# A change to a kernel

A Trainium2 kernel in raw Bass. Each change is traced through the code before it is run; then its result is given, and at the end why.

## The inputs

From the reference program:

~~~python
kernel_name = 'mk_gnn_resnorm_d1_gnn_r32_4e9b6c'
_drawn_inputs = setup_inputs
def setup_inputs(seed: int=0):
    np.random.seed(seed)
    _w = jnp.asarray
    def _rec_inputs():
        import jax
        import jax.numpy as jnp
        _gk = jax.random.key(seed)
        x = -0.000202 + 1 * jax.random.normal(jax.random.fold_in(_gk, 1), (3125, 128), jnp.float32)
        _s = jax.random.randint(jax.random.fold_in(_gk, 2), (25000,), 0, 3125, jnp.int32)
        _d = jax.random.randint(jax.random.fold_in(_gk, 3), (25000,), 0, 3125, jnp.int32)
        _loop = jnp.arange(3125, dtype=jnp.int32)
        src = jnp.concatenate([_s, _d, _loop])
        dst = jnp.concatenate([_d, _s, _loop])
        _o = jnp.argsort(dst, stable=True)
        src = src[_o]
        dst = dst[_o]
        edge_attr_128 = -8.513e-05 + 0.999844 * jax.random.normal(jax.random.fold_in(_gk, 12), (53125, 128), jnp.float32)
        return (x, src, dst, edge_attr_128)
    x, src, dst, edge_attr_128 = _rec_inputs()
    def _L0_gnn_setup():
        import jax, jax.numpy as jnp
        import numpy as np
        N_NODES = 50000
        N_EDGES = 20000
        EMB = 128
        BN_EPS = 1e-05
        key = jax.random.key(seed)
        ks = jax.random.split(key, 8)
        node_feat = jax.random.normal(ks[0], (N_NODES, EMB), dtype=jnp.float32)
        edge_feat = jax.random.normal(ks[1], (N_EDGES, EMB), dtype=jnp.float32)
        src = jax.random.randint(ks[2], (N_EDGES,), 0, N_NODES, dtype=jnp.int64)
        dst = jax.random.randint(ks[3], (N_EDGES,), 0, N_NODES, dtype=jnp.int64)
        eps = jnp.zeros((1,), dtype=jnp.float32)
        W1 = jax.random.normal(ks[4], (EMB, 2 * EMB), dtype=jnp.float32) * (1.0 / np.sqrt(EMB))
        b1 = jnp.zeros((2 * EMB,), dtype=jnp.float32)
        gamma = jnp.ones((2 * EMB,), dtype=jnp.float32)
        beta = jnp.zeros((2 * EMB,), dtype=jnp.float32)
        W2 = jax.random.normal(ks[5], (2 * EMB, EMB), dtype=jnp.float32) * (1.0 / np.sqrt(2 * EMB))
        b2 = jnp.zeros((EMB,), dtype=jnp.float32)
        return {'node_feat': node_feat, 'edge_feat': edge_feat, 'src': src, 'dst': dst, 'eps': eps, 'W1': W1, 'b1': b1, 'gamma': gamma, 'beta': beta, 'W2': W2, 'b2': b2}
    _L0_gnn_all = _L0_gnn_setup()
    _L0_gnn_in = {k: v for k, v in _L0_gnn_all.items() if k in ('eps', 'W1', 'b1', 'gamma', 'beta', 'W2', 'b2')}
    del _L0_gnn_all
    return {'x': x, 'src': src, 'dst': dst, 'edge_attr_128': edge_attr_128, 'L0_gnn_eps': _L0_gnn_in['eps'], 'L0_gnn_W1': _L0_gnn_in['W1'], 'L0_gnn_b1': _L0_gnn_in['b1'], 'L0_gnn_gamma': _L0_gnn_in['gamma'], 'L0_gnn_beta': _L0_gnn_in['beta'], 'L0_gnn_W2': _L0_gnn_in['W2'], 'L0_gnn_b2': _L0_gnn_in['b2']}
def setup_inputs(seed=0):
    import zlib
    import numpy as np
    out = dict(_drawn_inputs(seed))
    spreads = {'L0_gnn_b1': (0.0, 0.1),
     'L0_gnn_gamma': (1.0, 0.2),
     'L0_gnn_beta': (0.0, 0.1),
     'L0_gnn_b2': (0.0, 0.1)}
    factors = {}
    for name, (base, spread) in spreads.items():
        noise = np.random.default_rng([zlib.crc32(name.encode()), seed]).standard_normal(out[name].shape)
        drawn = base * np.exp(spread * noise) if base else spread * noise
        out[name] = jnp.asarray(drawn.astype(out[name].dtype))
    for name, factor in factors.items():
        out[name] = (out[name] * factor).astype(out[name].dtype)
    return out
~~~

## The kernel

This version passes the check below. Parts that the changes do not touch are left out, as marked.

~~~python
from contextlib import ExitStack
import concourse.bass as bass
from concourse import mybir
ALU = mybir.AluOpType
ACT = mybir.ActivationFunctionType
AX_X = mybir.AxisListType.X
F32 = mybir.dt.float32
F16 = mybir.dt.float16
BF16 = mybir.dt.bfloat16
I32 = mybir.dt.int32
P = 128
BANK = 512
LN_EPS = 1e-5
BN_EPS = 1e-5
ROWS = 2
GROUP = P * ROWS
WIN = 20
WIN_A = 12
FROM_B = 4
WIN_B = WIN - FROM_B
GROUPS_C = 156
BLOCKS_C = (10, 26, 31, 31, 30, 20, 8)
CHUNK = 2
CHUNKS = 4
SLOTS = 7
BATCH = 4
BATCHES = 3
CARRY = 8
RING_K = 6
AHEAD = 3
BANKS_C = 3
ACC = 3
SUMS = 5
BANKS_S = 3
LAG = 2
SETTLE = 2
MARGIN = 36
SPARE = 72
LOADS = 16
PAD = 8192
PARTS = 3
SPREAD = 4
X_RATE = 3
LATE = 14
BATCHES_G = 2
def gnn_layer(nc, x, src, dst, edge, eps, w1, b1, gamma, beta, w2, b2, out):
    N, D = x.shape
    E = src.shape[0]
    H = w1.shape[1]
    HH = H // P
    NT = -(-N // P)
    NL = N - (NT - 1) * P
    NB = -(-N // BANK)
    Q = -(-E // (2 * GROUP))
    QW = 2 * GROUP
    QL = E - (Q - 1) * QW
    QB = 16 * (Q // 16)
    G = 2 * Q
    GL = E - (G - 1) * GROUP
    T = G * ROWS
    GC = GROUPS_C
    NG = G - GC
    QC = GC // 2
    HJ = 2 * ROWS
    F = len(BLOCKS_C)
    ENDS = [sum(BLOCKS_C[:f + 1]) for f in range(F)]
    def nominal(g):
        return g * GROUP * N // E
    STARTS = [0] + [2 * ((nominal(g) - MARGIN) // 2) for g in ENDS[:-1]]
    CNT = 2 * -(-(nominal(GC - 1) + 1 + MARGIN + WIN) // 2)
    SIZES = [hi - lo for lo, hi in zip(STARTS, STARTS[1:] + [CNT])]
    KEYS_A = NT * WIN_A
    KEYS_B = NT * WIN_B
    KEYS = NT * WIN
    def in_window(w):
        return (w + 1) * NG // G > w * NG // G
    C_AT = [w for w in range(G) if not in_window(w)]
    G_AT = [w for w in range(G) if in_window(w)]
    C_OF = {w: m for m, w in enumerate(C_AT)}
    G_OF = {w: n for n, w in enumerate(G_AT)}
    READY = [C_AT[g - 1] + SETTLE for g in ENDS[:-1]] + [G]
    UNITS = NT * PARTS
    def units(w):
        for f in range(F - 1):
            if READY[f] <= w < READY[f + 1]:
                n, i = READY[f + 1] - READY[f], w - READY[f]
                return f, UNITS * i // n, UNITS * (i + 1) // n
        return 0, 0, 0
    EARLY = STARTS[-1] // BANK
    KB = -(-GC // CARRY)
    assert D == P and H == HH * P and 0 < GL and Q <= P and QW - QL <= GL and GC % 2 == 0 and ENDS[-1] == GC
    assert KEYS <= BANK and max(SIZES) <= BANK and C_AT[0] == 0 and G_AT[-1] == G - 1 and GC % CHUNK == 0
    assert NG > SLOTS and 4 * (NB - 1) + 1 == NT
    def width(b):
        return min(BANK, N - b * BANK)
    def rows_of(t):
        return NL if t == NT - 1 else P
    x_main = x[0:(NT - 1) * P, :].rearrange("(t p) d -> p t d", p=P)
    out_v = out[0:(NT - 1) * P, :].rearrange("(t p) d -> p t d", p=P)
    with ExitStack() as ctx:
        def sb(name, shape, dt=F32):
            return ctx.enter_context(nc.sbuf_tensor(name, shape, dt))
        def sem(name):
            return ctx.enter_context(nc.semaphore(name))
        big = sb("big", [P, NT * CNT // 2])
        at = [0]
        def part(n):
            v = big[:, at[0]:at[0] + n]
            at[0] += n
            assert at[0] <= NT * CNT // 2
            return v
        cnt = big[:, :].bitcast(F16).rearrange("p (t n) -> p t n", t=NT)
        hT = part(HH * N).rearrange("p (h n) -> p h n", h=HH)
        oN = part(NT * D).rearrange("p (t d) -> p t d", d=D)
        hit_all = part(NB * BANK).rearrange("p (b n) -> p b n", b=NB)
        msg = part(ROWS * D).rearrange("p (j d) -> p j d", d=D)
        grow = part(ROWS * D).rearrange("p (j d) -> p j d", d=D)
        iota_b = part(BANK)
        zeros = part(P)
        dcol = part(T)
        src_all = part(T).bitcast(I32)
        rl = part(2 * BANK).rearrange("p (a n) -> p a n", a=2)
        bst = part(HH * NB * 6).rearrange("p (h b s) -> p h b s", h=HH, b=NB)
        lst = part(NT * 6).rearrange("p (t s) -> p t s", s=6)
        lag = part(NT * 2).rearrange("p (t s) -> p t s", s=2)
        lsd, lrs, lnb = (part(NT) for _ in range(3))
        at[0] = 0
        relq, keyq, loq, srcf, dstf = (part(QW)[0:Q, :] for _ in range(5))
        hiq = part(QW)[0:Q, :].bitcast(I32)
        carryq, nextq = (part(GROUP)[0:QC, :] for _ in range(2))
        xN = sb("xN", [P, NT, D])
        xp = sb("xp", [P, NT, PARTS, D], BF16)
        aggT = sb("aggT", [P, N + WIN])
        w1_sb = sb("w1_sb", [P, H])
        w2_sb = sb("w2_sb", [P, HH, D])
        col = sb("col", [P, 3, HH])
        row = sb("row", [1, D + 1])
        ones = sb("ones", [P, P])
        ident = sb("ident", [P, P])
        iota_w = sb("iota_w", [P, BATCH * ROWS, WIN])
        iota_k = sb("iota_k", [P, KEYS_B + FROM_B], F16)
        iota_c = sb("iota_c", [P, CARRY, NT])
        pads = sb("pads", [P, ROWS])
        b2e = sb("b2e", [P, D + 1])
        rows = sb("rows", [P, 2, QW + 2])
        dstq = rows[0:Q, 0, 0:QW + 1].bitcast(I32)
        srcq = rows[0:Q, 1, 0:QW].bitcast(I32)
        xr = rows[:, :, 0:QW].rearrange("p a (t d) -> p a t d", d=D)
        firsts = sb("firsts", [1, G], I32)
        most = sb("most", [Q, HJ])
        least = sb("least", [Q, HJ])
        top = sb("top", [Q, HJ])
        bottom = sb("bottom", [Q, HJ])
        gap = sb("gap", [Q, 2])
        spot = sb("spot", [Q, 2])
        away = sb("away", [Q, 2])
        TESTS = 20
        over = sb("over", [Q, TESTS + 2])
        wide = sb("wide", [P, 1], I32)
        rel = sb("rel", [P, T])
        key = sb("key", [P, GC * ROWS, 2], F16)
        lo = sb("lo", [P, GC * ROWS, 2], F16)
        carry = sb("carry", [P, GC])
        srci = sb("srci", [P, NG * ROWS], I32)
        idx = sb("idx", [P, ROWS], I32)
        ebuf = sb("ebuf", [P, CHUNKS, CHUNK, ROWS * D])
        egat = sb("egat", [P, SLOTS, ROWS * D])
        hit_c = sb("hit_c", [P, BATCHES, BATCH * ROWS, WIN])
        hit_g = sb("hit_g", [P, BATCHES_G, BATCH * ROWS, WIN])
        hit_k = sb("hit_k", [P, RING_K, KEYS_A + KEYS_B], F16)
        hit_l = sb("hit_l", [P, RING_K, ROWS, P], F16)
        hit_n = sb("hit_n", [P, 2, CARRY, NT], F16)
        tick = sb("tick", [P, 2])
        bag = sb("bag", [P, HH, 2])
        sd = sb("sd", [P, HH])
        rsd = sb("rsd", [P, HH])
        scl = sb("scl", [P, HH])
        ms = sb("ms", [P, HH])
        sft = sb("sft", [P, HH])
        epsc = sb("epsc", [P, 2])
        warm = sb("warm", [1, 1])
        ps = ctx.enter_context(nc.psum_tensor("ps", [P, 8, BANK], F32))
        dst_loaded = sem("dst_loaded")
        src_loaded = sem("src_loaded")
        firsts_loaded = sem("firsts_loaded")
        x_loaded = sem("x_loaded")
        x_padded = sem("x_padded")
        row_loaded = sem("row_loaded")
        weights_loaded = sem("weights_loaded")
        tail_loaded = sem("tail_loaded")
        constants_made = sem("constants_made")
        ident_made = sem("ident_made")
        bounds_made = sem("bounds_made")
        rel_rows_made = sem("rel_rows_made")
        key_rows_made = sem("key_rows_made")
        carry_rows_made = sem("carry_rows_made")
        place_rows_made = sem("place_rows_made")
        src_rows_made = sem("src_rows_made")
        tests_made = sem("tests_made")
        worst_found = sem("worst_found")
        worst_shared = sem("worst_shared")
        rel_turned = sem("rel_turned")
        src_turned = sem("src_turned")
        lo_turned = sem("lo_turned")
        key_turned = sem("key_turned")
        carry_turned = sem("carry_turned")
        slots_made = sem("slots_made")
        lo_made = sem("lo_made")
        b2_shared = sem("b2_shared")
        b2_ready = sem("b2_ready")
        path_known = sem("path_known")
        x_turned = sem("x_turned")
        x_scaled = sem("x_scaled")
        x_rest_made = sem("x_rest_made")
        x_first_made = sem("x_first_made")
        x_middle_made = sem("x_middle_made")
        x_last_made = sem("x_last_made")
        x_b2_added = sem("x_b2_added")
        spare_zeroed = sem("spare_zeroed")
        chunk_hits_made = sem("chunk_hits_made")
        slot_hits_made = sem("slot_hits_made")
        key_hits_made = sem("key_hits_made")
        carry_hits_made = sem("carry_hits_made")
        window_summed = sem("window_summed")
        window_added = sem("window_added")
        counts_made = sem("counts_made")
        counts_stored = sem("counts_stored")
        sums_complete = sem("sums_complete")
        block_multiplied = sem("block_multiplied")
        block_added = sem("block_added")
        gen_rows_made = sem("gen_rows_made")
        gen_sources_made = sem("gen_sources_made")
        gen_rows_turned = sem("gen_rows_turned")
        gen_columns_made = sem("gen_columns_made")
        gen_iota_made = sem("gen_iota_made")
        gen_zeros_made = sem("gen_zeros_made")
        gen_edges_loaded = sem("gen_edges_loaded")
        gather_released = sem("gather_released")
        gen_rows_gathered = sem("gen_rows_gathered")
        gen_indices_staged = sem("gen_indices_staged")
        gen_messages_made = sem("gen_messages_made")
        gen_hits_made = sem("gen_hits_made")
        gen_products_made = sem("gen_products_made")
        hidden_made = sem("hidden_made")
        hidden_stored = sem("hidden_stored")
        hidden_stats_made = sem("hidden_stats_made")
        hidden_moments_made = sem("hidden_moments_made")
        deviation_made = sem("deviation_made")
        scale_steps = sem("scale_steps")
        table_warmed = sem("table_warmed")
        relu_half0_made = sem("relu_half0_made")
        half1_scaled = sem("half1_scaled")
        relu_half1_made = sem("relu_half1_made")
        rows_made = sem("rows_made")
        row_stats_made = sem("row_stats_made")
        row_moments_made = sem("row_moments_made")
        row_deviations_made = sem("row_deviations_made")
        row_inverses_made = sem("row_inverses_made")
        row_shifts_made = sem("row_shifts_made")
        rows_normalised = sem("rows_normalised")
        rows_written = sem("rows_written")
        slot_gathered = [sem(f"slot_gathered{k}") for k in range(SLOTS)]
        chunk_loaded = [sem(f"chunk_loaded{a}") for a in range(CHUNKS)]
        slot_loaded = [sem(f"slot_loaded{k}") for k in range(SLOTS)]
        def upper(v):
            return v.bitcast(BF16).rearrange("p t (d two) -> p t d two", two=2)[:, :, :, 1]
        block = ctx.enter_context(nc.Block())
        edge_g = edge[0:(G - 1) * GROUP, :].rearrange("(g p j) d -> p g (j d)", p=P, j=ROWS)
        tail_r = GL // ROWS
        tail_v = edge[(G - 1) * GROUP:(G - 1) * GROUP + tail_r * ROWS, :].rearrange("(p j) d -> p (j d)", j=ROWS)
        tail_1 = edge[E - 1:E, :]
        k_tail = (NG - 1) % SLOTS
        def pieces(b):
            return 4 * b, min(4 * b + 4, NT)
        def columns_of(g):
            return max(0, nominal(g) - MARGIN) // BANK, min(N - 1, nominal(g) + MARGIN + WIN) // BANK
        early_g = columns_of(GC)[0]
        X_ORDER = [0] + [b for i in range(NB) for b in (early_g + i, 1 + i) if (b < NB if b >= early_g else b == 1 + i)]
        X_ORDER = list(dict.fromkeys(X_ORDER))
        X_TILES = [(i, t) for i, b in enumerate(X_ORDER) for t in range(*pieces(b))]
        @block.sync
        def _(sp):
            sp.dma_start(dstq[0:QB, 0:QW], dst[0:QB * QW].rearrange("(q c) -> q c", c=QW)).then_inc(dst_loaded, 16)
            sp.dma_start(dstq[QB:Q - 1, 0:QW],
                         dst[QB * QW:(Q - 1) * QW].rearrange("(q c) -> q c", c=QW)).then_inc(dst_loaded, 16)
            sp.dma_start(dstq[Q - 1:Q, 0:QL], dst[(Q - 1) * QW:E].unsqueeze(0)).then_inc(dst_loaded, 16)
            sp.dma_start(dstq[Q - 1:Q, QL:QW], dst[E - (QW - QL):E].unsqueeze(0)).then_inc(dst_loaded, 16)
            sp.dma_start(xN[:, 0:NT - 1, :], x_main).then_inc(x_loaded, 16)
            sp.wait_ge(x_padded, 1)
            sp.dma_start(xN[0:NL, NT - 1, :], x[(NT - 1) * P:N, :]).then_inc(x_loaded, 16)
            def chunk(c):
                sp.dma_start(ebuf[:, c % CHUNKS, :, :],
                             edge_g[:, c * CHUNK:(c + 1) * CHUNK, :]).then_inc(chunk_loaded[c % CHUNKS], 16)
            def slot(n):
                k = n % SLOTS
                if n < NG - 1:
                    sp.dma_start(egat[:, k, :], edge_g[:, GC + n, :]).then_inc(slot_loaded[k], 16)
                else:
                    sp.dma_start(egat[tail_r:tail_r + 1, k, 0:D], tail_1).then_inc(tail_loaded, 16)
                    sp.dma_start(egat[0:tail_r, k, :], tail_v).then_inc(tail_loaded, 16)
                    sp.wait_ge(tail_loaded, 32)
                    sp.sem_inc(slot_loaded[k], 16)
            for n in range(SLOTS):
                slot(n)
                if n < CHUNKS:
                    chunk(n)
            sp.wait_ge(path_known, 1)
            flag = sp.value_load(wide[0:1, 0:1], min_val=0, max_val=1)
            with sp.If(flag != 0):
                def group(g):
                    sp.dma_start(ebuf[:, 0, 0, :], edge_g[:, g, :]).then_inc(gen_edges_loaded, 16)
                for a in range(CHUNKS):
                    sp.wait_ge(chunk_loaded[a], 16)
                for k in range(SLOTS):
                    sp.wait_ge(slot_loaded[k], 16)
                group(0)
                with sp.Fori(1, G - 1) as g:
                    sp.wait_ge(gen_messages_made, g * 2)
                    group(g)
                sp.wait_ge(gen_messages_made, (G - 1) * 2)
                sp.dma_start(ebuf[tail_r:tail_r + 1, 0, 0, 0:D], tail_1).then_inc(tail_loaded, 16)
                sp.wait_ge(tail_loaded, 16)
                sp.dma_start(ebuf[0:tail_r, 0, 0, :], tail_v).then_inc(gen_edges_loaded, 16)
            with sp.Else():
                for w in range(G):
                    if w in G_OF:
                        if G_OF[w] + SLOTS < NG:
                            sp.wait_ge(window_summed, w + 1)
                            slot(G_OF[w] + SLOTS)
                    elif C_OF[w] % CHUNK == CHUNK - 1 and C_OF[w] // CHUNK + CHUNKS < GC // CHUNK:
                        sp.wait_ge(window_summed, w + 1)
                        chunk(C_OF[w] // CHUNK + CHUNKS)
            for b in range(NB):
                t0, t1 = pieces(b)
                sp.wait_ge(rows_normalised, t1)
                if t1 < NT:
                    sp.dma_start(out_v[:, t0:t1, :], oN[:, t0:t1, :]).then_inc(rows_written, 16)
                else:
                    sp.dma_start(out[(NT - 1) * P:N, :], oN[0:NL, NT - 1, :]).then_inc(rows_written, 16)
            sp.wait_ge(rows_written, 16 * NB)
        @block.gpsimd
        def _(pool):
            nc.gpsimd.memset(xN[:, NT - 1, :], 0.0).then_inc(x_padded, 1)
            nc.gpsimd.iota(ident[:, :], [[1, P]], base=0, channel_multiplier=-1,
                           allow_small_or_imprecise_dtypes=True).then_inc(constants_made, 1)
            nc.gpsimd.memset(ones[:, :], 1.0).then_inc(constants_made, 1)
            nc.gpsimd.iota(spot[:, :], [[1, 2]], base=0, channel_multiplier=2,
                           allow_small_or_imprecise_dtypes=True).then_inc(constants_made, 1)
            nc.gpsimd.iota(pads[:, :], [[1, ROWS]], base=0, channel_multiplier=ROWS,
                           allow_small_or_imprecise_dtypes=True).then_inc(constants_made, 1)
            nc.gpsimd.iota(iota_w[:, :, :], [[0, BATCH * ROWS], [1, WIN]], base=0, channel_multiplier=0,
                           allow_small_or_imprecise_dtypes=True).then_inc(constants_made, 1)
            nc.gpsimd.iota(iota_k[:, :], [[1, KEYS_B + FROM_B]], base=0, channel_multiplier=0,
                           allow_small_or_imprecise_dtypes=True).then_inc(constants_made, 1)
            nc.gpsimd.iota(iota_c[:, :, :], [[0, CARRY], [1, NT]], base=1, channel_multiplier=0,
                           allow_small_or_imprecise_dtypes=True).then_inc(constants_made, 1)
            pool.wait_ge(path_known, 1)
            flag = pool.value_load(wide[0:1, 0:1], min_val=0, max_val=1)
            def gather(to, ix, op=ALU.bypass):
                pool.sem_inc(gather_released, 1)
                return nc.gpsimd.indirect_dma_start(to, None, x[:, :], bass.IndirectOffsetOnAxis(ap=ix, axis=0),
                                                    compute_op=op)
            with pool.If(flag != 0):
                nc.gpsimd.iota(iota_b, [[1, BANK]], base=0, channel_multiplier=0,
                               allow_small_or_imprecise_dtypes=True).then_inc(gen_iota_made, 1)
                pool.wait_ge(gen_sources_made, 1)
                with pool.Fori(0, G) as g:
                    pool.wait_ge(gen_messages_made, g * 2)
                    nc.gpsimd.tensor_copy(idx[:, 0:ROWS],
                                          src_all[:, bass.ds(g * ROWS, ROWS)]).then_inc(gen_indices_staged, 1)
                    pool.wait_ge(gen_indices_staged, g + 1)
                    for j in range(ROWS):
                        gather(grow[:, j, :], idx[:, j:j + 1]).then_inc(gen_rows_gathered, 16)
                    pool.wait_ge(gen_rows_gathered, g * 32 + 32)
            with pool.Else():
                for n in range(NG):
                    k = n % SLOTS
                    pool.wait_ge(slot_loaded[k], 16 * (n // SLOTS) + 16)
                    for j in range(ROWS):
                        m = n * ROWS + j
                        gather(egat[:, k, j * D:(j + 1) * D], srci[:, m:m + 1], ALU.add).then_inc(slot_gathered[k], 16)
                pool.wait_ge(x_rest_made, NB)
                pool.wait_ge(x_first_made, NB)
            pool.wait_ge(x_turned, NB)
            pool.wait_ge(b2_ready, 2)
            nc.gpsimd.tensor_tensor(xN[:, :, :], xN[:, :, :], b2e[:, 0:D].unsqueeze(1).to_broadcast([P, NT, D]),
                                    ALU.add).then_inc(x_b2_added, 1)
        @block.scalar
        def _(act):
            act.dma_start(srcq[0:QB, :], src[0:QB * QW].rearrange("(q c) -> q c", c=QW)).then_inc(src_loaded, 16)
            act.dma_start(srcq[QB:Q - 1, :],
                          src[QB * QW:(Q - 1) * QW].rearrange("(q c) -> q c", c=QW)).then_inc(src_loaded, 16)
            act.dma_start(srcq[Q - 1:Q, 0:QL], src[(Q - 1) * QW:E].unsqueeze(0)).then_inc(src_loaded, 16)
            act.dma_start(srcq[Q - 1:Q, QL:QW], src[E - (QW - QL):E].unsqueeze(0)).then_inc(src_loaded, 16)
            nexts = dst[QW:Q * QW - QW].rearrange("(q c) -> q c", c=QW)[:, 0:1]
            act.dma_start(dstq[0:Q - 2, QW:QW + 1], nexts, allow_slow_non_contiguous=True).then_inc(dst_loaded, 16)
            act.dma_start(row[0:1, 0:D], b2.unsqueeze(0)).then_inc(row_loaded, 16)
            act.dma_start(row[0:1, D:D + 1], eps.unsqueeze(0)).then_inc(row_loaded, 16)
            act.dma_start(firsts[0:1, 0:G - 1], dst[0:(G - 1) * GROUP].rearrange("(a g c) -> a g c", a=1, c=GROUP)[:, :, 0],
                          allow_slow_non_contiguous=True).then_inc(firsts_loaded, 16)
            act.dma_start(firsts[0:1, G - 1:G], dst[(G - 1) * GROUP:(G - 1) * GROUP + 1].unsqueeze(0)
                          ).then_inc(firsts_loaded, 16)
            act.dma_start(w1_sb[:, :], w1).then_inc(weights_loaded, 16)
            act.dma_start(w2_sb[:, :, :], w2.rearrange("(h p) d -> p h d", p=P)).then_inc(weights_loaded, 16)
            for k, v in enumerate((b1, gamma, beta)):
                act.dma_start(col[:, k, :], v.rearrange("(h p) -> p h", p=P),
                              allow_slow_non_contiguous=True).then_inc(weights_loaded, 16)
            act.wait_ge(constants_made, 2)
            nc.scalar.activation(warm[0:1, 0:1], ones[0:1, 0:1], ACT.Sqrt).then_inc(table_warmed, 1)
            act.wait_ge(src_loaded, 64)
            nc.scalar.activation(srcf, srcq, ACT.Copy).then_inc(src_rows_made, 1)
            act.wait_ge(lo_turned, 1)
            lo_v = lo[:, :, :].rearrange("p (q k) two -> p q k two", k=HJ)
            for a in range(2):
                last = nc.scalar.activation(lo_v[:, :, :, a], ps[:, 4, 0:T].rearrange("p (k q) -> p q k", q=Q)[:, 0:QC, :], ACT.Copy)
            last.then_inc(lo_made, 1)
            def scale_x(i):
                b = X_ORDER[i]
                act.wait_ge(x_turned, i + 1)
                nc.scalar.activation(aggT[:, b * BANK:b * BANK + width(b)], ps[:, ACC + i % 2, 0:width(b)], ACT.Copy,
                                     scale=b2e[:, D:D + 1]).then_inc(x_scaled, 1)
            act.wait_ge(b2_ready, 2)
            act.wait_ge(path_known, 1)
            flag = act.value_load(wide[0:1, 0:1], min_val=0, max_val=1)
            with act.If(flag != 0):
                for i in range(NB):
                    scale_x(i)
            with act.Else():
                act.wait_ge(firsts_loaded, 32)
                for m in range(GC):
                    if m % LOADS == 0:
                        regs = [act.alloc_register(f"first_act{m + i}") for i in range(LOADS)]
                        act.load(regs, firsts[0:1, m:m + LOADS])
                        lows = [nc.snap(r, donate=True, min_val=0, max_val=CNT - WIN) for r in regs]
                    act.wait_ge(counts_made, m + 1)
                    if m == GC - LATE:
                        act.wait_ge(spare_zeroed, 1)
                    if m > 0:
                        act.wait_ge(counts_stored, m)
                    nc.scalar.activation(cnt[:, :, bass.ds(lows[m % LOADS], WIN)],
                                         ps[:, m % BANKS_C, 0:KEYS].rearrange("p (t n) -> p t n", n=WIN),
                                         ACT.Copy).then_inc(counts_stored, 1)
                    if m < NB:
                        scale_x(m)
                    if m % SPREAD == 2 and m // SPREAD < NB:
                        b = m // SPREAD
                        t0, t1 = pieces(b)
                        nc.scalar.activation(xp[:, t0:t1, 0, :], upper(xN[:, t0:t1, :]), ACT.Copy).then_inc(x_first_made, 1)
                        act.wait_ge(x_rest_made, b + 1)
                        nc.scalar.activation(xp[:, t0:t1, 1, :], upper(xr[:, b % 2, 0:t1 - t0, :]),
                                             ACT.Copy).then_inc(x_middle_made, 1)
            act.wait_ge(weights_loaded, 80)
            for n in range(NB * HH):
                b, h = n // HH, n % HH
                act.wait_ge(hidden_made, n + 1)
                nc.scalar.activation(hT[:, h, b * BANK:b * BANK + width(b)], ps[:, n % BANKS_C, 0:width(b)],
                                     ACT.Identity, bias=col[:, 0, h:h + 1]).then_inc(hidden_stored, 1)
            act.wait_ge(hidden_moments_made, HH)
            nc.scalar.activation(sd[:, :], bag[:, :, 1], ACT.Sqrt, bias=epsc[:, 0:1]).then_inc(deviation_made, 1)
            act.wait_ge(scale_steps, 4)
            for b in range(NB):
                hb = hT[:, 0, b * BANK:b * BANK + width(b)]
                nc.scalar.activation(hb, hb, ACT.Relu, scale=scl[:, 0:1], bias=sft[:, 0:1]).then_inc(relu_half0_made, 1)
            for b in range(NB + 1):
                if b < NB:
                    t0, t1 = pieces(b)
                    r = rows_of(t1 - 1)
                    act.wait_ge(row_moments_made, t1)
                    nc.scalar.activation(lsd[0:r, t0:t1], lag[0:r, t0:t1, 1], ACT.Sqrt,
                                         bias=epsc[0:r, 1:2]).then_inc(row_deviations_made, 1)
                if b > 0:
                    t0, t1 = pieces(b - 1)
                    r = rows_of(t1 - 1)
                    act.wait_ge(row_shifts_made, b)
                    for t in range(t0, t1):
                        k = (t - t0) * D
                        nc.scalar.activation(oN[0:r, t, :], ps[0:r, (b + 3) % 8, k:k + D], ACT.Identity,
                                             scale=lrs[0:r, t:t + 1], bias=lnb[0:r, t:t + 1]).then_inc(rows_normalised, 1)
        @block.tensor
        def _(pe):
            pe.wait_ge(ident_made, 1)
            pe.wait_ge(row_loaded, 32)
            pe.wait_ge(constants_made, 2)
            nc.tensor.matmul(ps[:, 7, 0:D + 1], ones[0:1, :], row[0:1, :], start=True, stop=True).then_inc(b2_shared, 1)
            def turn(bank, v, n):
                for k in range(n):
                    last = nc.tensor.transpose(ps[:, bank, k * Q:(k + 1) * Q], v(k), ident[0:Q, 0:Q])
                return last
            rel_v = relq.rearrange("q (h p j) -> q h j p", h=2, j=ROWS)
            src_v = srcf.rearrange("q (h p j) -> q h j p", h=2, j=ROWS)
            key_v = keyq.rearrange("q (t p) -> q t p", p=P)
            lo_v = loq.rearrange("q (t p) -> q t p", p=P)
            carry_v = carryq.rearrange("q (h p) -> q h p", p=P)
            pe.wait_ge(rel_rows_made, 1)
            turn(2, lambda k: rel_v[:, k // ROWS, k % ROWS, :], HJ).then_inc(rel_turned, 1)
            pe.wait_ge(place_rows_made, 2)
            turn(4, lambda k: lo_v[:, k, :], HJ).then_inc(lo_turned, 1)
            pe.wait_ge(src_rows_made, 1)
            turn(6, lambda k: src_v[:, k // ROWS, k % ROWS, :], HJ).then_inc(src_turned, 1)
            pe.wait_ge(key_rows_made, 2)
            turn(3, lambda k: key_v[:, k, :], HJ).then_inc(key_turned, 1)
            pe.wait_ge(carry_rows_made, 2)
            for k in range(2):
                last = nc.tensor.transpose(ps[:, 5, k * QC:(k + 1) * QC], carry_v[:, k, :], ident[0:QC, 0:QC])
            last.then_inc(carry_turned, 1)
            pe.wait_ge(worst_found, 2)
            pe.wait_ge(b2_ready, 1)
            nc.tensor.matmul(ps[:, 7, 0:1], ones[0:Q, :], over[:, TESTS + 1:TESTS + 2], start=True,
                             stop=True).then_inc(worst_shared, 1)
            def turn_x(n0, n1):
                for n in range(n0, min(n1, NT)):
                    i, t = X_TILES[n]
                    t0, t1 = pieces(X_ORDER[i])
                    r = rows_of(t)
                    k = (t - t0) * P
                    if n == 0:
                        pe.wait_ge(x_loaded, 32)
                    if t == t0 and i >= 2:
                        pe.wait_ge(x_scaled, i - 1)
                    last = nc.tensor.transpose(ps[:, ACC + i % 2, k:k + r], xN[0:r, t, :], ident[0:r, 0:r])
                    if t == t1 - 1:
                        last.then_inc(x_turned, 1)
            pe.wait_ge(path_known, 1)
            flag = pe.value_load(wide[0:1, 0:1], min_val=0, max_val=1)
            pe.wait_ge(slots_made, 6)
            pe.wait_ge(lo_made, 1)
            pe.wait_ge(weights_loaded, 80)
            def hidden(n0, n1):
                for n in range(n0, n1):
                    b, h = n // HH, n % HH
                    pe.wait_ge(sums_complete, b + 1)
                    if n >= BANKS_C:
                        pe.wait_ge(hidden_stored, n - BANKS_C + 1)
                    nc.tensor.matmul(ps[:, n % BANKS_C, 0:width(b)], w1_sb[:, h * P:(h + 1) * P],
                                     aggT[:, b * BANK:b * BANK + width(b)], start=True,
                                     stop=True).then_inc(hidden_made, 1)
            with pe.If(flag != 0):
                turn_x(0, NT)
                pe.wait_ge(x_scaled, NB)
                pe.wait_ge(gen_rows_made, 1)
                dst_v = dstf.rearrange("q (h p j) -> q h j p", h=2, j=ROWS)
                turn(0, lambda k: dst_v[:, k // ROWS, k % ROWS, :], HJ).then_inc(gen_rows_turned, 1)
                pe.wait_ge(gen_columns_made, 2)
                pe.wait_ge(gen_iota_made, 1)
                pe.wait_ge(gen_zeros_made, 1)
                for b in range(NB):
                    last = nc.tensor.matmul(ps[:, b, :], zeros, iota_b, start=True, stop=False,
                                            skip_group_check=True)
                last.then_inc(gen_products_made, 1)
                with pe.Fori(0, G) as g:
                    for j in range(ROWS):
                        pe.wait_ge(gen_hits_made, g * ROWS + j + 1)
                        for b in range(NB):
                            last = nc.tensor.matmul(ps[:, b, :], msg[:, j, :], hit_all[:, b, :], start=False,
                                                    stop=False, skip_group_check=True)
                        last.then_inc(gen_products_made, 1)
                for b in range(NB):
                    last = nc.tensor.matmul(ps[:, b, :], zeros, iota_b, start=False, stop=True,
                                            skip_group_check=True)
                last.then_inc(gen_products_made, 1)
                pe.wait_ge(sums_complete, NB)
                hidden(0, EARLY * HH)
            with pe.Else():
                def multiply(f, u0, u1):
                    for u in range(u0, u1):
                        t, n = u // PARTS, u % PARTS
                        if f == 0 and u % (4 * PARTS) == 0:
                            pe.wait_ge(x_first_made, t // 4 + 1)
                            pe.wait_ge(x_middle_made, t // 4 + 1)
                            pe.wait_ge(x_last_made, t // 4 + 1)
                        if u == 0:
                            pe.wait_ge(counts_stored, ENDS[f])
                            if f < 2:
                                pe.wait_ge(x_scaled, NB)
                            if f >= 2:
                                pe.wait_ge(block_added, f - 1)
                        last = nc.tensor.matmul(ps[:, ACC + f % 2, 0:SIZES[f]], xp[:, t, n, :],
                                                cnt[:, t, STARTS[f]:STARTS[f] + SIZES[f]], start=(u == 0),
                                                stop=(u == UNITS - 1), skip_group_check=True)
                        if u == UNITS - 1:
                            last.then_inc(block_multiplied, 1)
                def edge_sum(w, j, rows_v, hits_v):
                    last = nc.tensor.matmul(ps[:, SUMS + w % BANKS_S, 0:WIN], rows_v[:, j * D:(j + 1) * D], hits_v,
                                            start=(j == 0), stop=(j == ROWS - 1))
                    if j == ROWS - 1:
                        last.then_inc(window_summed, 1)
                def counted(m):
                    return ps[:, m % BANKS_C, 0:KEYS].rearrange("p (t n) -> p t n", n=WIN)
                def counts_a(m):
                    pe.wait_ge(key_hits_made, m + 1)
                    if m >= BANKS_C:
                        pe.wait_ge(counts_stored, m - BANKS_C + 1)
                    if m > 0:
                        if (m - 1) % CARRY == 0:
                            pe.wait_ge(carry_hits_made, (m - 1) // CARRY + 1)
                        nc.tensor.matmul(counted(m)[:, :, 0], hit_l[:, (m - 1) % RING_K, 1, :],
                                         hit_n[:, (m - 1) // CARRY % 2, (m - 1) % CARRY, :], start=True, stop=False,
                                         skip_group_check=True)
                    nc.tensor.matmul(counted(m)[:, :, 0:WIN_A], hit_l[:, m % RING_K, 0, :],
                                     hit_k[:, m % RING_K, 0:KEYS_A].rearrange("p (t n) -> p t n", n=WIN_A),
                                     start=(m == 0), stop=False, skip_group_check=True)
                def counts_b(m):
                    nc.tensor.matmul(counted(m)[:, :, FROM_B:WIN], hit_l[:, m % RING_K, 1, :],
                                     hit_k[:, m % RING_K, KEYS_A:KEYS_A + KEYS_B].rearrange("p (t n) -> p t n", n=WIN_B),
                                     start=False, stop=True, skip_group_check=True).then_inc(counts_made, 1)
                for w in range(G):
                    f, u0, u1 = units(w)
                    ua = u0 + (u1 - u0 + 1) // 2
                    multiply(f, u0, ua)
                    if w >= BANKS_S:
                        pe.wait_ge(window_added, w - BANKS_S + 1)
                    if w in G_OF:
                        n = G_OF[w]
                        k = n % SLOTS
                        if n % BATCH == 0:
                            pe.wait_ge(slot_hits_made, n // BATCH + 1)
                        pe.wait_ge(slot_gathered[k], 32 * (n // SLOTS) + 32)
                        rows_v = egat[:, k, :]
                        hits = hit_g[:, n // BATCH % BATCHES_G, :, :]
                        h = n % BATCH * ROWS
                    else:
                        m = C_OF[w]
                        a = m // CHUNK % CHUNKS
                        if m % BATCH == 0:
                            pe.wait_ge(chunk_hits_made, m // BATCH + 1)
# ... lines 626 to 666 left out
        def _(dve):
# ... lines 668 to 736 left out
            def spread(v):
                return v.rearrange("p (q k) -> p q k", k=HJ)
            def banked(b):
                return ps[:, b, 0:T].rearrange("p (k q) -> p q k", q=Q)
# ... lines 741 to 788 left out
            with dve.Else():
                def hits(g, n, to):
                    r = rel[:, g * ROWS:(g + n) * ROWS]
                    return nc.vector.tensor_tensor(to[:, 0:n * ROWS, :], iota_w[:, 0:n * ROWS, :],
                                                   r.unsqueeze(2).to_broadcast([P, n * ROWS, WIN]), ALU.is_equal)
                def hits_c(b):
                    if b >= BATCHES:
                        dve.wait_ge(window_summed, C_AT[BATCH * (b - BATCHES + 1) - 1] + 1)
                    hits(b * BATCH, min(BATCH, GC - b * BATCH), hit_c[:, b % BATCHES, :, :]).then_inc(chunk_hits_made, 1)
                def hits_g(b):
                    if b >= BATCHES_G:
                        dve.wait_ge(window_summed, G_AT[BATCH * (b - BATCHES_G + 1) - 1] + 1)
                    hits(GC + b * BATCH, min(BATCH, NG - b * BATCH), hit_g[:, b % BATCHES_G, :, :]).then_inc(slot_hits_made, 1)
# ... lines 802 to 805 left out
                    def pairs(v):
                        return v.rearrange("p (n two) -> p n two", two=2)
# ... lines 808 to 817 left out
                def hits_n(b):
                    if b >= 2:
                        dve.wait_ge(counts_made, CARRY * (b - 1) + 1)
                    n = min(CARRY, GC - b * CARRY)
                    k = carry[:, b * CARRY:b * CARRY + n]
                    nc.vector.tensor_tensor(hit_n[:, b % 2, 0:n, :], iota_c[:, 0:n, :],
                                            k.unsqueeze(2).to_broadcast([P, n, NT]), ALU.is_equal
                                            ).then_inc(carry_hits_made, 1)
                def rest(b):
                    t0, t1 = pieces(b)
                    if b >= 2:
                        dve.wait_ge(x_middle_made, b - 1)
                        dve.wait_ge(x_last_made, b - 1)
                    nc.vector.tensor_tensor(xr[:, b % 2, 0:t1 - t0, :], xN[:, t0:t1, :], upper(xN[:, t0:t1, :]),
                                            ALU.subtract).then_inc(x_rest_made, 1)
                def part_3(b):
                    t0, t1 = pieces(b)
                    v = xr[:, b % 2, 0:t1 - t0, :]
                    dve.wait_ge(x_rest_made, b + 1)
                    nc.vector.tensor_tensor(xp[:, t0:t1, 2, :], v, upper(v), ALU.subtract).then_inc(x_last_made, 1)
                def add_block(f, done):
                    dve.wait_ge(block_multiplied, f + 1)
                    dve.wait_ge(window_added, done)
                    v = aggT[:, STARTS[f]:STARTS[f] + SIZES[f]]
                    nc.vector.tensor_tensor(v, v, ps[:, ACC + f % 2, 0:SIZES[f]], ALU.add).then_inc(block_added, 1)
# ... lines 843 to 852 left out
                for w in range(G + LAG):
# ... lines 854 to 878 left out
                    if w in C_OF:
                        m = C_OF[w]
                        if m + AHEAD < GC:
                            hits_k(m + AHEAD)
                        if m % BATCH == 1 and m + BATCH - 1 < GC:
                            hits_c(m // BATCH + 1)
                        if m % CARRY == 2 and m // CARRY + 1 < KB:
                            hits_n(m // CARRY + 1)
                    elif w in G_OF and G_OF[w] % BATCH == 1 and G_OF[w] + BATCH - 1 < NG:
                        hits_g(G_OF[w] // BATCH + 1)
                    if w % SPREAD == 1 and w // SPREAD < NB:
                        rest(w // SPREAD)
                        part_3(w // SPREAD)
                    if w == SPREAD * NB:
                        dve.wait_ge(lo_turned, 1)
                        dve.wait_ge(src_turned, 1)
# ... lines 895 to 949 left out
_INS = ["x", "src", "dst", "edge_attr_128", "L0_gnn_eps", "L0_gnn_W1", "L0_gnn_b1", "L0_gnn_gamma",
        "L0_gnn_beta", "L0_gnn_W2", "L0_gnn_b2"]
def kernel(**inputs):
# ... lines 953 to 958 left out
    for name in _INS:
        a = _np.ascontiguousarray(inputs[name])
        arrays[f"in_{name}_dram"] = a
        args.append(nc.dram_tensor(f"in_{name}_dram", a.shape, _mybir.dt.from_np(a.dtype), kind="ExternalInput").ap())
    out = nc.dram_tensor("out_0_dram", tuple(inputs["x"].shape), _mybir.dt.float32, kind="ExternalOutput").ap()
# ... lines 964 to 967 left out
~~~

## The check

Each version is built for the chip and then run in the instruction-level simulator with its race detector on. The run must end, and the outputs must be finite and agree with the reference within bounds. A version can fail by a data race, a semaphore race, a deadlock, NaN or inf, wrong values, a read of memory that it has not written, or a refusal by the build. The simulator fills memory that was never written with NaN and refuses most reads of bytes that still belong to an earlier tile.

## Change 1, to the kernel above

~~~diff
--- before.py
+++ after.py
@@ -19,7 +19,7 @@
 FROM_B = 4
 WIN_B = WIN - FROM_B
 GROUPS_C = 156
-BLOCKS_C = (10, 26, 31, 31, 30, 20, 8)
+BLOCKS_C = (6, 10, 16, 25, 31, 31, 23, 10, 4)
 CHUNK = 2
 CHUNKS = 4
 SLOTS = 7
@@ -39,10 +39,11 @@
 LOADS = 16
 PAD = 8192
 PARTS = 3
-SPREAD = 4
+SPREAD = 2
 X_RATE = 3
 LATE = 14
 BATCHES_G = 2
+KEEP = 24
 def gnn_layer(nc, x, src, dst, edge, eps, w1, b1, gamma, beta, w2, b2, out):
     N, D = x.shape
     E = src.shape[0]
@@ -357,7 +358,6 @@
             pool.wait_ge(path_known, 1)
             flag = pool.value_load(wide[0:1, 0:1], min_val=0, max_val=1)
             def gather(to, ix, op=ALU.bypass):
-                pool.sem_inc(gather_released, 1)
                 return nc.gpsimd.indirect_dma_start(to, None, x[:, :], bass.IndirectOffsetOnAxis(ap=ix, axis=0),
                                                     compute_op=op)
             with pool.If(flag != 0):
@@ -369,6 +369,7 @@
                     nc.gpsimd.tensor_copy(idx[:, 0:ROWS],
                                           src_all[:, bass.ds(g * ROWS, ROWS)]).then_inc(gen_indices_staged, 1)
                     pool.wait_ge(gen_indices_staged, g + 1)
+                    pool.sem_inc(gather_released, 1)
                     for j in range(ROWS):
                         gather(grow[:, j, :], idx[:, j:j + 1]).then_inc(gen_rows_gathered, 16)
                     pool.wait_ge(gen_rows_gathered, g * 32 + 32)
@@ -376,6 +377,7 @@
                 for n in range(NG):
                     k = n % SLOTS
                     pool.wait_ge(slot_loaded[k], 16 * (n // SLOTS) + 16)
+                    pool.sem_inc(gather_released, 1)
                     for j in range(ROWS):
                         m = n * ROWS + j
                         gather(egat[:, k, j * D:(j + 1) * D], srci[:, m:m + 1], ALU.add).then_inc(slot_gathered[k], 16)
@@ -442,7 +444,7 @@
                                          ACT.Copy).then_inc(counts_stored, 1)
                     if m < NB:
                         scale_x(m)
-                    if m % SPREAD == 2 and m // SPREAD < NB:
+                    if m % SPREAD == SPREAD // 2 - 1 and m // SPREAD < NB:
                         b = m // SPREAD
                         t0, t1 = pieces(b)
                         nc.scalar.activation(xp[:, t0:t1, 0, :], upper(xN[:, t0:t1, :]), ACT.Copy).then_inc(x_first_made, 1)
~~~

### Trace

1. Hunks in order.
- `BLOCKS_C` goes from 7 to 9 blocks. This moves `ENDS`, `STARTS`, `SIZES`, `READY`, `units`, the slices of PSUM banks 3 and 4, and the `cnt` slices.
- `SPREAD` goes from 4 to 2, moving `rest`/`part_3` on Vector, the `xp` copies on Scalar and the `w == SPREAD * NB` point. `KEEP = 24` is added.
- `gather` loses its `sem_inc(gather_released, 1)`. One increment per group replaces it in both branches, ahead of two gathers.
- The Scalar test becomes `m % SPREAD == SPREAD // 2 - 1`, that is `m % 2 == 0`.

2. Constants: N=3125, E=53125, NT=25, NB=7, Q=104, G=208, NG=52, UNITS=75. Every fourth window is a gather window (3, 7, ...), so `C_AT[m] = m + m//3`.

3. Do the new blocks fit? They sum to 156, as the assert needs. `ENDS` = 6, 16, 32, 57, 88, 119, 142, 152, 156. `STARTS` = 0, 54, 204, 444, 822, 1288, 1756, 2102, 2252, with CNT 2392. `SIZES` = 54, 150, 240, 378, 466, 468, 346, 150, 140, all within 512 columns, one bank. EARLY = 2252//512 = 4; with the old end 148 it was 2192//512 = 4. Both asserts hold, and `big` keeps its size.

4. Gather increments: is `gather_released` waited on? No printed line waits on it. The gathers still follow `slot_loaded[k]`, or `gen_indices_staged` in the general branch, and each still adds 16 to its own semaphore. The two of one slot write separate halves of `egat`. Nothing printed depends on the removed increment.

5. Scalar copy at m=0: are the bytes of `xN` ordered? `scale_x(0)` comes first and waits `x_turned` 1, which follows the tensor queue's `x_loaded` 32. Its next wait, `x_rest_made` 1, comes from `rest(0)` at w=1, as before. `xr` has two slots; `rest(b)` for b>=2 waits `x_middle_made` and `x_last_made` b-1, releasing slot b%2. The last is `rest(6)` at w=13, needing the middle copy of b=4 at m=8, window 10. No cycle.

6. The point `w == SPREAD * NB` moves from 28 to 14. Its body is partly left out. The shown waits, `lo_turned` and `src_turned`, precede the `path_known` branch on the tensor queue and still close.

7. When does block 0 start? `READY[0] = C_AT[5] + 2 = 6 + 2 = 8`; formerly `C_AT[9] + 2 = 14`. The others are 22, 43, 76, 118, 159, 190, 203 and 208. `units(8)` gives f=0, u0=0, u1=75//14=5, ua=3, so `multiply(0, 0, 3)` is the first work of tensor iteration w=8.

8. Its waits at u=0 are `x_first_made`, `x_middle_made` and `x_last_made` 1, all from b=0; `counts_stored` 6, from m=0..5, whose windows end at 6; and, as f<2, `x_scaled` NB = 7.

9. Who makes the seventh `x_scaled`? On Scalar, `if m < NB: scale_x(m)` makes it at m=6. Before that, the iteration waits `counts_made` 7, incremented by `counts_b(6)` on the tensor queue. Group 6 has window `C_AT[6] = 6 + 2 = 8`: the same w=8, whose opening is the multiply. If each window counts its own group, `counts_b(6)` lies behind the wait that needs it.

10. Could counts run ahead of their window? The call sites of `counts_a`, `counts_b` and `turn_x` in the loop are left out. The printed evidence favours the same window: `m = C_OF[w]` is taken just before the cut, READY is built from `C_AT[g - 1]`, and Vector's `hits_n` waits fit that pace. Formerly group 6 at w=8 preceded the multiply at w=14 by six windows.

11. A second route: `scale_x(6)` needs `x_turned` 7, so all 25 tiles. Three per window (`X_RATE = 3`) after the head would give 24 tiles by w=7, the last at w=8, again behind the wait. That rate's use is also left out.

12. Later tiles: block 0 reaches u=72 at w=21 and needs `x_first_made` 7, made at m=12, window 16. Block 2 at w=43 needs block 0 added, multiplied by w=21. These close.

13. The foremost finding is the wait for `x_scaled` 7 at the head of window 8: the tensor queue would wait for Scalar's m=6, and Scalar for counts still behind it on the tensor queue. This holds on every schedule if counts are issued in their own window, which the printed lines suggest but do not show. The forecast is a hang.

Verdict before the run: it deadlocks (chance of passing: 32 in 100).

### Result

The version deadlocked.

~~~text
DeadlockException: Deadlock detected!
simulate(): machine quiescent with 11 timeline(s) still parked — deadlock:
  Core 0: PE waits for ACT, ACT waits for PE.
  The program has branches, so an instruction said to be still to come may never run.
  Core 0: PE is stuck at I-2529 (Matmult, kernel.py:579): x_scaled (Sem130) is 6 and must be >= 7. ACT I-989 (Activation, kernel.py:422) would add 1, but comes 3 instructions after I-982, where ACT is stuck.
  Core 0: ACT is stuck at I-982 (EventSemaphore, just before kernel.py:442): counts_made (Sem143) is 6 and must be >= 7. PE I-2541 (Matmult, kernel.py:605) would add 1, but comes 10 instructions after I-2529, where PE is stuck; 149 more instructions would add to it.
  Core 0: PL is stuck at I-501 (EventSemaphore, just before kernel.py:361): slot_loaded2 (Sem192) is 16 and must be >= 32. SP I-127 (DMACopy, kernel.py:298) would add 16, but comes 1 instruction after I-125, where SP is stuck; 6 more instructions would add to it.
  Core 0: DVE is stuck at I-5219 (EventSemaphore, just before kernel.py:880): window_summed (Sem141) is 8 and must be >= 9. PE I-2540 (Matmult, kernel.py:585) would add 1, but comes 9 instructions after I-2529, where PE is stuck; 199 more instructions would add to it.
  Core 0: SP is stuck at I-125 (DMACopy, kernel.py:293): window_summed (Sem141) is 8 and must be >= 10. P
~~~

## Trying a fix

Step 9 found this. The message confirms its same-window premise: the tensor queue at I-2529 needs `x_scaled` 7 and holds 6; Scalar at I-982 needs `counts_made` 7 and holds 6. The six-group first block in `BLOCKS_C` set it off; block 0 must open after window 8.

~~~diff
--- before.py
+++ after.py
@@ -20,5 +20,5 @@
 WIN_B = WIN - FROM_B
 GROUPS_C = 156
-BLOCKS_C = (6, 10, 16, 25, 31, 31, 23, 10, 4)
+BLOCKS_C = (8, 8, 16, 25, 31, 31, 23, 10, 4)
 CHUNK = 2
 CHUNKS = 4
~~~

`READY[0]` becomes `C_AT[7] + 2` = 11, after `counts_b(6)` and `counts_b(7)`. The wait stays whole, since `scale_x(6)` still uses block 0's bank 3. `SIZES` opens 84, 120; later ends are unchanged. Block 0 spreads 75 units over 11 windows and reaches u=72 at w=21, after the copies made at window 16. The risks are left-out lines: a tile pace too slow for window 11, or a wait on the old `gather_released` count. Both look unlikely. Chance of passing: 85 in 100.

The patched version passed the check.

The pass confirms that block 0's wait closes at window 11, that the tiles arrive in time and that no left-out wait on the branch that the run took hangs on the old `gather_released` count, which the try guessed; it was not run on a chip. The patch cures the fault, giving up three windows of block 0's earlier start. "block 0 must open after window 8" is too strong: issuing `multiply` behind window 8's counts would also break the cycle that the message shows, though that order was not run.

## Why change 1 failed

The deciding rule comes from the code and the message: an in-order queue cannot wait for a result that needs its own later instruction. `pe.wait_ge(x_scaled, NB)` is such a wait as soon as block 0 opens no later than the window that counts group 6.

Before the change a first block of 10 opened at window `C_AT[9] + 2 = 14`, six windows after group 6, and nothing else in the printed code kept the two apart. The wait is a semaphore wait on a program-order matmul stream, so a chip would likely hang too (not run).

The trace in hindsight. The forecast was right, and steps 8 and 9 decided it.

Step 9's "If each window counts its own group" and step 10's reading rested on left-out call sites; I-2541, behind I-2529, settles that group 6 is counted behind the wait. Step 11's second route, `x_turned` 7 behind the wait, is not shown by the message: Scalar stops earlier, at `counts_made`. No run shows that route; in the patched version all tiles are turned in time for a wait at window 11. The chance of 32 reflected the hidden call sites.

To carry over. When a change moves a wait to an earlier place on its queue, directly or through a size or a schedule, find the new place and check that every increment the wait needs depends on no instruction that comes later on that same queue.
